# A change to a kernel

A Trainium2 kernel in raw Bass. Each change is traced through the code before it is run; then its result is given, and at the end why.

## The inputs

From the reference program:

~~~python
kernel_name = 'mk_decoder_preln_d1_seqx_r8_c2bf46'
~~~

The reference program's inputs, by name, type and shape:

~~~text
x: float32 [64, 64, 256]
ctx_2048: float32 [64, 64, 256]
L0_attn_wqkv: float32 [768, 256]
L0_attn_wg: float32 [256, 256]
L0_attn_wo: float32 [256, 256]
L0_attn_gn_weight: float32 [4]
L0_attn_gn_bias: float32 [4]
L0_xattn_Wq: float32 [256, 256]
L0_xattn_bq: float32 [256]
L0_xattn_Wk: float32 [256, 256]
L0_xattn_bk: float32 [256]
L0_xattn_Wv: float32 [256, 256]
L0_xattn_bv: float32 [256]
L0_xattn_Wo: float32 [256, 256]
L0_xattn_bo: float32 [256]
L0_ffn_w_gate: float32 [16, 256]
L0_ffn_wg: float32 [16, 256, 176]
L0_ffn_wu: float32 [16, 256, 176]
L0_ffn_wd: float32 [16, 176, 256]
L0_ffn_sg: float32 [256, 352]
L0_ffn_su: float32 [256, 352]
L0_ffn_sd: float32 [352, 256]
~~~

## The kernel

This version passes the check below. Parts that the changes do not touch are left out, as marked.

~~~python
from collections import namedtuple
from contextlib import ExitStack
import numpy as np
import concourse.bass as bass
from concourse import mybir
F32 = mybir.dt.float32
BF16 = mybir.dt.bfloat16
I32 = mybir.dt.int32
U32 = mybir.dt.uint32
ALU = mybir.AluOpType
ACT = mybir.ActivationFunctionType
AX_X = mybir.AxisListType.X
P = 128
BATCH, SEQ, D = 64, 64, 256
TOKENS = BATCH * SEQ
NT = TOKENS // P
KC = D // P
RH, RD = 4, 64
ROT = RD // 2
XH, XD = 16, 16
E, TOPK, INNER = 16, 4, 176
HI = INNER // 2
SH = 2 * INNER
SHC = [(0, 128), (128, 128), (256, 96)]
# ... lines 25 to 38 left out
def tile_at(n, c):
    return Tile(2 * n + c, n + c // 2, c % 2)
def constants():
# ... lines 42 to 46 left out
    scale = base[None, :] ** ((t - SEQ // 2) / f(512.0))[:, None]
    scale = np.concatenate([scale, scale], axis=-1)
# ... lines 49 to 57 left out
    decay = np.stack([np.where(own, g ** np.maximum(lag, 0).astype(f), f(0)) for g in gamma], axis=1)
# ... lines 59 to 75 left out
def build(nc, io, out, rows_dram):
    with ExitStack() as ctx:
        def sb(name, shape, dt=F32):
            return ctx.enter_context(nc.sbuf_tensor(name, shape, dt))
# ... lines 80 to 84 left out
        w_o = sb("w_o", [P, KC, D])
# ... lines 86 to 89 left out
        w_sg = sb("w_sg", [P, KC, SH])
        w_su = sb("w_su", [P, KC, SH])
        w_sd = sb("w_sd", [P, len(SHC), D])
# ... lines 93 to 96 left out
        ident = sb("ident", [P, P])
        head_mean = sb("head_mean", [P, P])
        before_f = sb("before_f", [P, P])
        before = sb("before", [P, P], BF16)
        ones = sb("ones", [P, P], BF16)
        small = sb("small", [P, 64])
        expert_no, region0, minus_half, eye3 = small[:, 0:16], small[:, 16:32], small[:, 32:36], small[0:3, 36:39]
# ... lines 104 to 113 left out
        xin = pair("xin", [P, D])
        ctx_t = pair("ctx_t", [P, KC, P])
        x1 = pair("x1", [P, D])
        x2 = pair("x2", [P, D])
        xn1 = sb("xn1", [P, D])
        xn2 = sb("xn2", [P, D])
        row3 = pair("row3", [P, RW])
        xn3 = [r[:, 0:D] for r in row3]
        token_no = sb("token_no", [P, NT])
        stats = [sb(f"stats{s}", [P, 6]) for s in range(3)]
# ... lines 124 to 129 stand in the diff
        cos_part = sb("cos_part", [P, 2, P])
        sin_part = sb("sin_part", [P, 2, P])
        qk_rot = sb("qk_rot", [P, 2, P])
        k_pass = sb("k_pass", [P, P])
        q_rot = sb("q_rot", [P, RH, P])
# ... lines 135 to 141 stand in the diff
        gvar = sb("gvar", [P, 4])
        grstd = sb("grstd", [P, 4])
        gscale = sb("gscale", [P, 4])
        gshift = sb("gshift", [P, 4])
# ... lines 146 to 153 left out
        my = sb("my", [P, KC, P])
# ... lines 155 to 164 left out
        attn_n = sb("attn_n", [P, D])
        attn_t = sb("attn_t", [P, KC, P])
# ... lines 167 to 180 left out
        sh_a = sb("sh_a", [P, len(SHC), P])
        x3 = pair("x3", [P, D])
# ... lines 183 to 193 left out
        def carve(t, widths):
            flat, lists, at = t[:, :, :].rearrange("p a b -> p (a b)"), [], 0
            for number, cols in widths:
                lists.append([flat[:, at + q * cols:at + (q + 1) * cols] for q in range(number)])
                at += number * cols
# ... lines 199 to 205 left out
        tile_tmp = sb("tile_tmp", [P, NET])
        two = sb("two", [P, 1])
        bank = [ctx.enter_context(nc.psum_tensor(f"bank{b}", [P, 512], F32)) for b in range(8)]
# ... lines 209 to 220 stand in the diff
        xin_in = [sem(f"xin_in{p}") for p in range(2)]
        ctx_in = [sem(f"ctx_in{p}") for p in range(2)]
        scat_done = [sem(f"scat_done{p}") for p in range(2)]
        xe_in = [sem(f"xe_in{b}") for b in range(XB)]
        x3_done = [sem(f"x3_done{p}") for p in range(2)]
# ... lines 226 to 233 left out
        def stage_tiles(n, c):
            peeled = type(n) is int
            return [tile_at(n, c - s) if not peeled or 0 <= c - s < NT else None for s in range(STAGES)]
        def through(n, c, s):
            t = tile_at(n, c - s).t + 1
            return min(max(t, 0), NT) if type(n) is int else t
        def at(T, op, *more):
            if T:
                op(T, *more)
        def past(eng, s, v):
            if type(v) is int and v <= 0:
                return
            eng.wait_ge(s, v)
        def alone(eng, s, v):
            if type(v) is int and v <= 0:
                return
            eng.wait_ge(s, v)
            eng.sem_inc(S["passed"], 1)
# ... lines 252 to 259 left out
        def _(sp):
            def load_x(T):
                past(sp, S["x1_out"], T.t - 1)
                sp.dma_start(xin[T.p][:, :], io["x"][bass.ds(T.t * P, P), :]).then_inc(xin_in[T.p], 16)
            def load_ctx(T):
# ... lines 265 to 278 left out
            for dst, src in ((w_xq, "w_xq"), (w_xkv, "w_xkv"), (w_xo, "w_xo"), (w_route, "w_route"), (w_sg, "w_sg"), (w_su, "w_su")):
                sp.dma_start(flat(dst[:, :, :]), io[src]).then_inc(S["weights_in"], 16)
            for j, (r0, rows) in enumerate(SHC):
                sp.dma_start(w_sd[0:rows, j, :], io["w_sd"][r0:r0 + rows, :]).then_inc(S["weights_in"], 16)
# ... lines 283 to 291 left out
            def store_x3(T):
                sp.wait_ge(S["xall_out"], T.t + 1)
                sp.dma_start(out[bass.ds(T.t * P, P), :], x3[T.p][:, :]).then_inc(x3_done[T.p], 16)
# ... lines 295 to 303 stand in the diff
                if peeled and LOOPS <= c - LOOP0 - 2 * LOOPS + LOOPS < E:
                    load_expert(c - LOOP0 - LOOPS)
            steps(sp, step)
            for p in range(2):
                sp.wait_ge(scat_done[p], 16 * TOPK * NT // 2)
# ... lines 309 to 323 left out
            for p in range(2):
                sp.wait_ge(x3_done[p], 16 * NT // 2)
        @block.gpsimd
        def _(pl):
            nc.gpsimd.memset(q_rot[:, :, :], 0.0)
            nc.gpsimd.memset(q_pass[:, :, :], 0.0)
# ... lines 330 to 338 stand in the diff
                past(pl, S["qrot_out"], T.t)
                nc.gpsimd.tensor_tensor(qk_rot[:, :, :], cos_part[:, :, :], sin_part[:, :, :], ALU.add
                                        ).then_inc(S["rot_out"], 1)
            def values(T, q):
                pl.wait_ge(S["prob_out"], T.t + 1)
                past(pl, S["attn_out"], QCH * T.t + q - 1)
# ... lines 345 to 347 left out
                nc.gpsimd.tensor_tensor(o, pr.unsqueeze(2).to_broadcast([P, QH, XD, XH]),
                                        vv.unsqueeze(1).to_broadcast([P, QH, XD, XH]), ALU.mult).then_inc(S["av_out"], 1)
            def tanh_part(T):
                pl.wait_ge(S["rec_out"], T.t + 1)
                past(pl, S["mish_out"], T.t)
                nc.gpsimd.tensor_tensor(th_g[:, :], n_g[:, :], rec_g[:, :], ALU.mult).then_inc(S["th_out"], 1)
            def group_affine(T):
                pl.wait_ge(S["gvar_out"], T.t + 1)
                past(pl, S["y_out"], T.t)
                nc.gpsimd.tensor_tensor(grstd[:, :], gvar[:, :], minus_half, ALU.pow).then_inc(S["pchain"], 1)
                pl.wait_ge(S["pchain"], 3 * T.t + 1)
                nc.gpsimd.tensor_tensor(gscale[:, :], grstd[:, :], gn_w[:, :], ALU.mult).then_inc(S["pchain"], 1)
                pl.wait_ge(S["pchain"], 3 * T.t + 2)
                nc.gpsimd.tensor_tensor(grstd[:, :], moments[:, 0:4], gscale[:, :], ALU.mult).then_inc(S["pchain"], 1)
                pl.wait_ge(S["pchain"], 3 * T.t + 3)
                nc.gpsimd.tensor_tensor(gshift[:, :], gn_b[:, :], grstd[:, :], ALU.subtract).then_inc(S["gaff_out"], 1)
            def gate(T):
                pl.wait_ge(S["y_out"], T.t + 1)
                pl.wait_ge(S["mish_out"], T.t + 1)
                nc.gpsimd.tensor_tensor(my[:, :, :], mish[:, :].rearrange("p (k t) -> p k t", k=KC), y_sb[:, :, :],
                                        ALU.mult).then_inc(S["my_out"], 1)
            def scatter(T):
                alone(pl, S["rows_out"], T.t + 1)
                for k in range(TOPK):
                    pl.indirect_dma_start(rows_dram, bass.IndirectOffsetOnAxis(ap=row_u[T.p][:, k:k + 1], axis=0),
# ... lines 373 to 390 stand in the diff
                alone(pl, xe_in[b], 16 * (turn + 1))
                nc.gpsimd.tensor_copy(token[b][:, :], xe[b][:, D + E:RW])
                nc.gpsimd.tensor_copy(weight[b][:, :], xe[b][:, bass.ds(e + D, 1)]).then_inc(S["meta_out"], 1)
            def add_rows(j, b):
                alone(pl, S["add_done"], 16 * j)
                alone(pl, S["ey_out"], j + 1)
                pl.indirect_dma_start(out, bass.IndirectOffsetOnAxis(ap=token[b][:, :], axis=0), ye[b % 2], None,
                                      compute_op=ALU.add).then_inc(S["add_done"], 16)
            pl.wait_ge(S["tab_out"], 1)
            pl.wait_ge(S["dump_in"], 16)
            for p in range(2):
                pl.wait_ge(x3_done[p], 16 * NT // 2)
# ... lines 403 to 412 left out
        def _(act):
            def copy_t(T, dst, ready, done):
                act.wait_ge(ready, T.t + 1)
                nc.scalar.activation(dst.rearrange("p a b -> p (a b)"), bank[0][:, 0:D], ACT.Copy).then_inc(done, 1)
            def kv_copy(T):
# ... lines 418 to 420 left out
            def route_exp(T):
                act.wait_ge(S["lmax_out"], T.t + 1)
                nc.scalar.activation(exp_l[:, :], bank[3][:, 0:E], ACT.Exp, bias=neg_max[:, 0:1],
                                     accum_out=sum_l[:, 0:1]).then_inc(S["expl_out"], 1)
            def value_copy(T):
# ... lines 426 to 428 left out
            def pass_copy(T):
# ... lines 430 to 434 left out
            def rot_copy(T):
                act.wait_ge(S["rot_out"], T.t + 1)
                for h in range(RH):
                    r = slice(ROT * h, ROT * h + ROT)
                    last = nc.scalar.activation(q_rot[r, h, :], qk_rot[r, 0, :], ACT.Copy)
                last.then_inc(S["qrot_out"], 1)
            def gate_exp(T):
                act.wait_ge(S["gm_out"], T.t + 1)
                past(act, S["ng_out"], T.t)
                nc.scalar.activation(e_g[:, :], gm[:, :], ACT.Exp).then_inc(S["eg_out"], 1)
            def gate_rec(T):
                act.wait_ge(S["ng_out"], T.t + 1)
                nc.scalar.activation(ln_g[:, :], n_g[:, :], ACT.Ln, bias=two[:, 0:1]).then_inc(S["achain"], 1)
                act.wait_ge(S["achain"], T.t + 1)
                past(act, S["th_out"], T.t)
                nc.scalar.activation(rec_g[:, :], ln_g[:, :], ACT.Exp, scale=-1.0).then_inc(S["rec_out"], 1)
            def shared_silu(T):
                act.wait_ge(S["sg_ps"], T.t + 1)
                past(act, S["sha_out"], T.t)
# ... lines 454 to 463 stand in the diff
                nc.scalar.activation(prob[T.p][:, :], score_sub[:, :], ACT.Exp).then_inc(S["prob_out"], 1)
            def group_norm(T):
                act.wait_ge(S["gaff_out"], T.t + 1)
                past(act, S["my_out"], T.t)
                for j in range(4):
                    last = nc.scalar.activation(
                        y_sb[:, j // 2, SEQ * (j % 2):SEQ * (j % 2) + SEQ], bank[6][:, SEQ * j:SEQ * j + SEQ],
                        ACT.Identity, bias=gshift[:, j:j + 1], scale=gscale[:, j:j + 1])
                last.then_inc(S["y_out"], 1)
            act.wait_ge(S["consts"], 1)
# ... lines 474 to 494 stand in the diff
                past(act, S["egu_ps"], j - 1)
                nc.scalar.activation(xeT[p].rearrange("p a b -> p (a b)"), bank[p][:, 0:D], ACT.Copy).then_inc(S["eT_sb"], 1)
            def silu(j, p):
                act.wait_ge(S["egu_ps"], j + 1)
                past(act, S["ea_out"], j - 1)
                nc.scalar.activation(he[p], bank[2 + p][:, 0:INNER], ACT.Silu).then_inc(S["eh_out"], 1)
            def weigh(j, b):
                act.wait_ge(S["ey_ps"], j + 1)
                act.wait_ge(S["meta_out"], j + 1)
                past(act, S["add_done"], 16 * (j - 1))
                nc.scalar.activation(ye[b % 2], bank[6 + b % 2][:, 0:D], ACT.Copy, scale=weight[b][:, 0:1]
# ... lines 506 to 516 left out
            groups(act, NET // XB - 1, lambda n, j, b: expert_step(n, j, b, first=type(j) is int and j == 0), XB)
            for b in range(XB):
                expert_step(NET // XB - 1, NET - XB + b, b, turn=b < XB - 2, up=b < XB - 1)
            weigh(NET - 1, XB - 1)
        @block.tensor
        def _(pe):
            pe.wait_ge(S["tables_in"], 16 * 10)
            pe.wait_ge(S["ret_weights_in"], 16 * 4)
# ... lines 525 to 532 stand in the diff
                    last = nc.tensor.transpose(bank[0][:, k * P:(k + 1) * P], src[:, k * P:(k + 1) * P], ident[:, :])
# ... lines 534 to 539 stand in the diff
                for k in range(KC):
                    mm(bank[5][:, 0:D], xT2[:, k, :], w_xq[:, k, :], start=(k == 0), stop=False)
                add_bias(bank[5][:, 0:D], 0, D, True).then_inc(S["q_ps"], 1)
            def keys_values(T):
                pe.wait_ge(ctx_in[T.p], 16 * (T.half + 1))
                for k in range(KC):
                    mm(bank[6][:, :], ctx_t[T.p][:, k, :], w_xkv[:, k, :], start=(k == 0), stop=False)
                add_bias(bank[6][:, :], D, 2 * D, True).then_inc(S["kv_ps"], 1)
            def logits(T):
                pe.wait_ge(S["xT3_sb"], T.t + 1)
                for k in range(KC):
                    last = mm(bank[3][:, 0:E], xT3[:, k, :], w_route[:, k, :], start=(k == 0), stop=(k == KC - 1))
                last.then_inc(S["logit_ps"], 1)
            def rot_in(T):
                pe.wait_ge(S["xT1_sb"], T.t + 1)
                for f in range(4):
                    for k in range(KC):
                        last = mm(bank[1][:, f * P:(f + 1) * P], w_qk[:, k, f, :], xT1[:, k, :], start=(k == 0), stop=(k == KC - 1))
                last.then_inc(S["qk_ps"], 1)
            def pass_in(T):
                for f in range(2):
                    for k in range(KC):
                        mm(bank[2][:, f * P:(f + 1) * P], w_qk[:, k, 4 + f, :], xT1[:, k, :], start=(k == 0), stop=(k == KC - 1))
                for k in range(KC):
                    last = mm(bank[2][:, D:2 * D], xT1[:, k, :], w_v[:, k, :], start=(k == 0), stop=(k == KC - 1))
                last.then_inc(S["pv_ps"], 1)
            def gate_in(T):
                past(pe, S["mish_out"], T.t)
                for f in range(KC):
                    for k in range(KC):
                        last = mm(bank[4][:, f * P:(f + 1) * P], w_g[:, k, f * P:(f + 1) * P], xT1[:, k, :],
                                  start=(k == 0), stop=(k == KC - 1))
                last.then_inc(S["g_ps"], 1)
            def cross_out(T):
# ... lines 574 to 580 stand in the diff
                mm(bank[3][:, E:2 * E], ones[:, :], chosen[:, :], start=True, stop=True).then_inc(S["rank_ps"], 1)
            def ret_scores(T):
                pe.wait_ge(S["qrot_out"], T.t + 1)
                pe.wait_ge(S["pass_out"], T.t + 1)
                mm(bank[3][:, :], qk_rot[:, 1, :], q_rot[:, :, :].rearrange("p h t -> p (h t)"), start=True, stop=False)
                mm(bank[3][:, :], k_pass[:, :], q_pass[:, :, :].rearrange("p h t -> p (h t)"), start=False,
                   stop=True).then_inc(S["sc_ps"], 1)
            def shared_in(T, w, b, done):
                pe.wait_ge(S["xT3_sb"], T.t + 1)
                for j, (r0, rows) in enumerate(SHC):
                    for k in range(KC):
                        last = mm(bank[b][0:rows, j * P:(j + 1) * P], w[:, k, r0:r0 + rows], xT3[:, k, :],
                                  start=(k == 0), stop=(k == KC - 1))
                last.then_inc(done, 1)
            def retain(T):
                pe.wait_ge(S["att_out"], T.t + 1)
                pe.wait_ge(S["v_out"], T.t + 1)
                for h in range(RH):
                    last = mm(bank[6][RD * (h % 2):RD * (h % 2) + RD, (h // 2) * P:(h // 2 + 1) * P],
                              v_sb[:, h * RD:(h + 1) * RD], att_t[:, h * P:(h + 1) * P], start=True, stop=True)
                last.then_inc(S["ret_ps"], 1)
            def group_moments(T):
                pe.wait_ge(S["sums_out"], T.t + 1)
                mm(bank[3][:, 0:8], head_mean[:, :], sums[:, :], start=True, stop=True).then_inc(S["stat_ps"], 1)
# ... lines 605 to 674 stand in the diff
            pe.wait_ge(S["tab_out"], 1)
            def e_turn(j, turn, b):
                p = b % 2
                pe.wait_ge(xe_in[b], 16 * (turn + 1))
                past(pe, S["eT_sb"], j - 1)
                for k in range(KC):
                    last = nc.tensor.transpose(bank[p][:, k * P:(k + 1) * P], xe[b][:, k * P:(k + 1) * P], ident[:, :])
                last.then_inc(S["eT_ps"], 1)
            def expert_of(j):
                return pe.value_load(table[0:1, 0, bass.ds(j, 1)], min_val=0, max_val=E - 1)
            def e_up(j, e, p):
                pe.wait_ge(S["eT_sb"], j + 1)
                past(pe, S["ea_out"], j - 1)
                for k in range(KC):
                    last = mm(bank[2 + p][:, 0:2 * INNER], xeT[p][:, k, :],
                              w_gu[:, bass.ds(e, 1), k, :].rearrange("p e n -> p (e n)"), start=(k == 0), stop=(k == KC - 1))
                last.then_inc(S["egu_ps"], 1)
            def e_turn2(j, p):
                pe.wait_ge(S["ea_out"], j + 1)
                past(pe, S["eaT_sb"], j - 1)
                for k in range(2):
                    last = nc.tensor.transpose(bank[4 + p][0:HI, k * P:(k + 1) * P], ae[p][:, k * HI:(k + 1) * HI], ident[:, :])
                last.then_inc(S["eaT_ps"], 1)
            def e_down(j, e, p):
                pe.wait_ge(S["eaT_sb"], j + 1)
                past(pe, S["ey_out"], j - 1)
                for k in range(2):
                    last = mm(bank[6 + p][:, 0:D], aeT[p][:, k, :],
# ... lines 703 to 729 left out
        def _(dve):
# ... lines 731 to 744 left out
            link(v.scalar_tensor_tensor(out=bias_r[:, :], in0=bias_mid[:, :], scalar=eye3[:, 1:2], in1=bias_r[:, :],
                                        op0=ALU.mult, op1=ALU.add))
            link(v.scalar_tensor_tensor(out=bias_parts[:, :], in0=bias_lo[:, :], scalar=eye3[:, 2:3], in1=bias_r[:, :],
                                        op0=ALU.mult, op1=ALU.add))
# ... lines 749 to 753 left out
            v.tensor_copy(padding[:, D + E:RW], small[:, 57:58]).then_inc(S["padding_out"], 1)
            v.memset(chosen[:, :], 0.0).then_inc(S["prep"], 1)
            ch = {k: sem(f"chain_{k}") for k in ("ln1", "ln2", "ln3", "gn", "top", "rows", "soft")}
# ... lines 757 to 784 stand in the diff
                    dve.wait_ge(S["kv_out"], T.t + 1)
                past(dve, S["score_out"], QCH * T.t + q - 1)
                qq = bank[5][:, q * QH * XD:(q + 1) * QH * XD].rearrange("p (h d) -> p h d", d=XD)
                kk = kv[T.p][:, 0:D].rearrange("p (g d) -> p g d", d=XD)
                v.tensor_tensor(prod[:, q % 2, :].rearrange("p (h g d) -> p h g d", h=QH, g=XH),
                                qq.unsqueeze(2).to_broadcast([P, QH, XH, XD]),
                                kk.unsqueeze(1).to_broadcast([P, QH, XH, XD]), ALU.mult).then_inc(S["prod_out"], 1)
            def q_sum(T, q):
# ... lines 793 to 796 left out
            def soft_max(T):
                dve.wait_ge(S["score_out"], QCH * (T.t + 1))
                s3 = scores[:, :].rearrange("p (h g) -> p h g", g=XH)
                v.tensor_reduce(score_max[:, :], s3, AX_X, ALU.max).then_inc(ch["soft"], 1)
# ... lines 801 to 804 left out
            def soft_sum(T):
# ... lines 806 to 810 left out
            def a_sum(T, q):
# ... lines 812 to 815 left out
            def a_norm(T):
# ... lines 817 to 822 left out
            def rotate(T):
# ... lines 824 to 827 left out
                v.tensor_tensor(sin_part[:, :, :], b3[:, 2:4, :], rot_tab[:, 2:4, :], ALU.mult).then_inc(S["rot_parts"], 1)
            def gate_min(T):
                dve.wait_ge(S["g_ps"], T.t + 1)
                past(dve, S["eg_out"], T.t)
                v.tensor_scalar(gm[:, :], bank[4][:, 0:D], 18.0, None, ALU.min).then_inc(S["gm_out"], 1)
            def gate_n(T):
                dve.wait_ge(S["eg_out"], T.t + 1)
                past(dve, S["th_out"], T.t)
                v.scalar_tensor_tensor(out=n_g[:, :], in0=e_g[:, :], scalar=2.0, in1=e_g[:, :], op0=ALU.add,
                                       op1=ALU.mult).then_inc(S["ng_out"], 1)
            def gate_mish(T):
                dve.wait_ge(S["th_out"], T.t + 1)
                past(dve, S["my_out"], T.t)
                v.tensor_tensor(mish[:, :], bank[4][:, 0:D], th_g[:, :], ALU.mult).then_inc(S["mish_out"], 1)
# ... lines 842 to 852 stand in the diff
                past(dve, S["gaff_out"], T.t)
                v.tensor_copy(moments[:, :], bank[3][:, 0:8]).then_inc(c, 1)
                dve.wait_ge(c, 2 * T.t + 1)
                v.scalar_tensor_tensor(out=neg_msq[:, :], in0=moments[:, 0:4], scalar=-1.0, in1=moments[:, 0:4],
                                       op0=ALU.mult, op1=ALU.mult).then_inc(c, 1)
# ... lines 858 to 869 stand in the diff
            def route_top(T):
                c = ch["top"]
                prob_l = row3[T.p][:, D:D + E]
                dve.wait_ge(S["expl_out"], T.t + 1)
                v.reciprocal(rec_l[:, :], sum_l[:, :]).then_inc(c, 1)
                dve.wait_ge(c, 6 * T.t + 1)
                v.tensor_scalar(prob_l, exp_l[:, :], rec_l[:, 0:1], None, ALU.mult).then_inc(c, 1)
                v.tensor_copy(row3[T.p][:, D + E:RW], token_no[:, bass.ds(T.t, 1)]).then_inc(c, 1)
                alone(dve, c, 6 * T.t + 3)
# ... lines 879 to 882 left out
                v.tensor_tensor(pick[:, :, :], expert_no.unsqueeze(1).to_broadcast([P, TOPK, E]),
                                idx8[:, 0:TOPK].unsqueeze(2).to_broadcast([P, TOPK, E]), ALU.is_equal).then_inc(c, 1)
# ... lines 885 to 888 left out
            def route_rows(T):
                c = ch["rows"]
                dve.wait_ge(S["rank_ps"], T.t + 1)
                v.tensor_tensor(row_of[:, :], bank[3][:, 0:E], row_base[:, :], ALU.add).then_inc(c, 1)
                dve.wait_ge(c, 4 * T.t + 1)
                v.tensor_tensor(row_base[:, :], bank[3][:, E:2 * E], row_base[:, :], ALU.add).then_inc(c, 1)
                v.tensor_tensor(pick_row[:, :, :], pick[:, :, :], row_of[:, :].unsqueeze(1).to_broadcast([P, TOPK, E]),
                                ALU.mult).then_inc(c, 1)
                dve.wait_ge(c, 4 * T.t + 3)
                v.tensor_reduce(row_f[:, :], pick_row[:, :, :], AX_X, ALU.add).then_inc(c, 1)
                past(dve, scat_done[T.p], 16 * TOPK * T.half)
                dve.wait_ge(c, 4 * T.t + 4)
                v.tensor_copy(row_u[T.p][:, :], row_f[:, :]).then_inc(S["rows_out"], 1)
            def shared_mul(T):
                dve.wait_ge(S["shs_out"], T.t + 1)
                dve.wait_ge(S["su_ps"], T.t + 1)
# ... lines 905 to 950 stand in the diff
            link(v.tensor_tensor(cnt[:, 0:E], row_base[:, :], region0, ALU.subtract))
            link(v.memset(cnt[:, E:E + 1], 0.0))
            link(v.tensor_scalar(cnt[:, :], cnt[:, :], float(P - 1), None, ALU.add))
# ... lines 954 to 957 left out
            link(v.tensor_tensor_scan(cum[:, :], row0[:, :], cnt[:, :], 0.0, ALU.mult, ALU.add))
            link(v.tensor_tensor(cnt[:, :], cum[:, :], cnt[:, :], ALU.subtract))
            link(v.tensor_scalar(row0[:, :], small[:, 40:40 + NX], float(REG), None, ALU.mult))
# ... lines 961 to 1032 left out
~~~

## The check

Each version is built for the chip and then run in the instruction-level simulator with its race detector on. The run must end, and the outputs must be finite and agree with the reference within bounds. A version can fail by a data race, a semaphore race, a deadlock, NaN or inf, wrong values, a read of memory that it has not written, or a refusal by the build. The simulator fills memory that was never written with NaN and refuses most reads of bytes that still belong to an earlier tile. The race detector takes semaphore waits and drains, with what follows from them, as order. Queue order serves between TensorE's matmuls and transposes, except in the row-tile case below; on another engine it does not order a compute instruction's write after an earlier compute instruction's read, whatever the distance. It also counts as data races, when nothing orders them, two engines on one PSUM bank and 32-partition quadrant, reads included; two matmuls from different row tiles of one tiling mode into one bank and quadrant; and two Pool instructions in which different Q7 cores both read or both write the same 16 partitions, the cores being counted from each operand's start partition. A wait on an engine's compute instruction covers its earlier compute instructions. Most reads of SBUF or PSUM bytes last written under another tensor's name are refused, padding included.

## Change 1, to the kernel above

~~~diff
--- before.py
+++ after.py
@@ -124,6 +124,7 @@
         mv = [sb(f"mv{s}", [P, 2]) for s in range(3)]
         var_eps = [sb(f"var_eps{s}", [P, 1]) for s in range(3)]
         rstd = [sb(f"rstd{s}", [P, 1]) for s in range(3)]
+        ln_bias = [sb(f"ln_bias{s}", [P, 1]) for s in range(3)]
         xT1 = sb("xT1", [P, KC, P])
         xT2 = sb("xT2", [P, KC, P])
         xT3 = sb("xT3", [P, KC, P])
@@ -135,7 +136,7 @@
         q_pass = sb("q_pass", [P, RH, P])
         v_sb = sb("v_sb", [P, D])
         att_t = sb("att_t", [P, RH * P])
-        ret_sq = sb("ret_sq", [P, D])
+        ret_terms = sb("ret_terms", [P, 2, D])
         sums = sb("sums", [P, 8])
         moments = sb("moments", [P, 8])
         neg_msq = sb("neg_msq", [P, 4])
@@ -209,12 +210,12 @@
         names = """passed tables_in ret_weights_in weights_in bias_in consts prep
             ln1_var ln1_rstd ln1_out ln2_var ln2_rstd ln2_out ln3_var ln3_rstd ln3_out
             xT1_ps xT1_sb xT2_ps xT2_sb xT3_ps xT3_sb
-            qk_ps pv_ps g_ps rot_parts rot_out qrot_out pass_out v_out sc_ps att_out ret_ps sq_out sums_out stat_ps
+            qk_ps pv_ps g_ps rot_parts rot_out qrot_out pass_out v_out sc_ps att_out ret_ps sums_out stat_ps
             gvar_out gaff_out y_out gm_out eg_out ng_out rec_out th_out mish_out my_out wo_ps x1_out
             q_ps kv_ps kv_out prod_out score_out sub_out prob_out psum_out prec_out
             av_out attn_out attnn_out aT_ps aT_sb xo_ps x2_out
             logit_ps expl_out lmax_out top_out chosen_out rank_ps rows_out
-            sg_ps su_ps shs_out sha_out shd_ps xall_out chain pchain achain
+            sg_ps su_ps shs_out sha_out shd_ps xall_out chain pchain achain ln_chain0 ln_chain1 ln_chain2
             expert_w0 tail_out tab_out padding_in padding_out fill_out meta_out add_done dump_in
             eT_ps eT_sb egu_ps eh_out ea_out eaT_ps eaT_sb ey_ps ey_out""".split()
         S = {n: sem(n) for n in names}
@@ -295,9 +296,9 @@
             def step(n, c):
                 peeled = type(n) is int
                 T = stage_tiles(n, c)
-                if not peeled or c + 1 < NT:
-                    load_x(tile_at(n, c + 1))
-                at(T[0], load_ctx)
+                if not peeled or c > 0:
+                    at(T[0], load_x)
+                at(T[1], load_ctx)
                 at(T[4], store_x3)
                 if not peeled and c == LOOP0:
                     load_expert(n)
@@ -330,9 +331,14 @@
             nc.gpsimd.memset(padding[:, :], 0.0).then_inc(S["padding_in"], 1)
             nc.gpsimd.memset(ones[:, :], 1.0).then_inc(S["consts"], 1)
             pl.wait_ge(S["tables_in"], 16 * 10)
-            def rstd_of(T, s, ready, done):
+            def ln_scale(T, s, ready, done, used):
                 pl.wait_ge(ready, T.t + 1)
-                nc.gpsimd.tensor_tensor(rstd[s][:, :], var_eps[s][:, :], minus_half[:, 0:1], ALU.pow).then_inc(done, 1)
+                past(pl, used, T.t)
+                nc.gpsimd.tensor_tensor(rstd[s][:, :], var_eps[s][:, :], minus_half[:, 0:1], ALU.pow
+                                        ).then_inc(S[f"ln_chain{s}"], 1)
+                alone(pl, S[f"ln_chain{s}"], T.t + 1)
+                nc.gpsimd.tensor_scalar(ln_bias[s][:, :], mv[s][:, 0:1], rstd[s][:, 0:1], -1.0, ALU.mult, ALU.mult
+                                        ).then_inc(done, 1)
             def rot_sum(T):
                 pl.wait_ge(S["rot_parts"], T.t + 1)
                 past(pl, S["sc_ps"], T.t)
@@ -373,18 +379,18 @@
                                           row3[T.p][:, :], None).then_inc(scat_done[T.p], 16)
             def step(n, c):
                 T = stage_tiles(n, c)
+                at(T[1], rot_sum)
+                at(T[3], values, 0)
+                at(T[2], ln_scale, 1, S["ln2_var"], S["ln2_rstd"], S["ln2_out"])
+                at(T[3], values, 1)
+                at(T[3], values, 2)
+                at(T[0], ln_scale, 0, S["ln1_var"], S["ln1_rstd"], S["ln1_out"])
+                at(T[3], values, 3)
                 at(T[1], tanh_part)
-                at(T[3], rstd_of, 2, S["ln3_var"], S["ln3_rstd"])
+                at(T[4], scatter)
                 at(T[1], group_affine)
+                at(T[3], ln_scale, 2, S["ln3_var"], S["ln3_rstd"], S["ln3_out"])
                 at(T[1], gate)
-                at(T[0], rstd_of, 0, S["ln1_var"], S["ln1_rstd"])
-                at(T[2], values, 0)
-                at(T[1], rstd_of, 1, S["ln2_var"], S["ln2_rstd"])
-                at(T[2], values, 1)
-                at(T[2], values, 2)
-                at(T[0], rot_sum)
-                at(T[2], values, 3)
-                at(T[4], scatter)
             steps(pl, step)
             def row_meta(j, turn, b):
                 e = pl.value_load(table[0:1, 0, bass.ds(j, 1)], min_val=0, max_val=E - 1)
@@ -454,10 +460,40 @@
                 nc.scalar.activation(sh_s[:, 0:2, :], bank[1][:, 0:2 * P].rearrange("p (a b) -> p a b", a=2), ACT.Silu)
                 nc.scalar.activation(sh_s[0:96, 2, :], bank[1][0:96, 2 * P:3 * P], ACT.Silu).then_inc(S["shs_out"], 1)
                 nc.scalar.preload_act_table_set("natural_log_exp_and_others")
-            def square(T):
+            def group_sums(T):
                 act.wait_ge(S["ret_ps"], T.t + 1)
-                past(act, S["sums_out"], T.t)
-                nc.scalar.activation(ret_sq[:, :], bank[6][:, 0:D], ACT.Square).then_inc(S["sq_out"], 1)
+                past(act, S["stat_ps"], T.t)
+                for k, f in enumerate((ACT.Copy, ACT.Square)):
+                    for j in range(4):
+                        cols = slice(SEQ * j, SEQ * j + SEQ)
+                        last = nc.scalar.activation(ret_terms[:, k, cols], bank[6][:, cols], f,
+                                                    accum_out=sums[:, 4 * k + j:4 * k + j + 1])
+                last.then_inc(S["sums_out"], 1)
+            def normalise(T, s, src, dst):
+                act.wait_ge(S[f"ln{s + 1}_rstd"], T.t + 1)
+                nc.scalar.activation(dst, src, ACT.Identity, bias=ln_bias[s][:, 0:1], scale=rstd[s][:, 0:1]
+                                     ).then_inc(S[f"ln{s + 1}_out"], 1)
+            def ln1_out(T):
+                past(act, S["xT1_ps"], T.t)
+                normalise(T, 0, xin[T.p][:, :], xn1[:, :])
+            def ln2_out(T):
+                past(act, S["xT2_ps"], T.t)
+                normalise(T, 1, x1[T.p][:, :], xn2[:, :])
+            def ln3_out(T):
+                past(act, scat_done[T.p], 16 * TOPK * T.half)
+                normalise(T, 2, x2[T.p][:, :], xn3[T.p])
+            def residual1(T):
+                act.wait_ge(S["wo_ps"], T.t + 1)
+                past(act, S["xo_ps"], T.t - 1)
+                nc.scalar.activation(x1[T.p][:, :], bank[7][:, 0:D], ACT.Copy).then_inc(S["x1_out"], 1)
+            def residual2(T):
+                act.wait_ge(S["xo_ps"], T.t + 1)
+                past(act, S["shd_ps"], T.t - 1)
+                nc.scalar.activation(x2[T.p][:, :], bank[7][:, 0:D], ACT.Copy).then_inc(S["x2_out"], 1)
+            def residual3(T):
+                act.wait_ge(S["shd_ps"], T.t + 1)
+                past(act, x3_done[T.p], 16 * T.half)
+                nc.scalar.activation(x3[T.p][:, :], bank[7][:, 0:D], ACT.Copy).then_inc(S["xall_out"], 1)
             def soft_exp(T):
                 act.wait_ge(S["sub_out"], T.t + 1)
                 past(act, S["av_out"], QCH * (T.t - 1))
@@ -474,21 +510,27 @@
             nc.scalar.preload_act_table_set("natural_log_exp_and_others")
             def step(n, c):
                 T = stage_tiles(n, c)
+                at(T[4], route_exp)
+                at(T[4], shared_silu)
+                at(T[2], residual1)
+                at(T[2], ln2_out)
+                at(T[2], copy_t, xT2[:, :, :], S["xT2_ps"], S["xT2_sb"])
+                at(T[1], gate_rec)
+                at(T[2], kv_copy)
+                at(T[1], rot_copy)
+                at(T[1], value_copy)
+                at(T[1], pass_copy)
+                at(T[4], residual3)
+                at(T[0], ln1_out)
+                at(T[1], group_sums)
+                at(T[3], copy_t, attn_t[:, :, :], S["aT_ps"], S["aT_sb"])
+                at(T[0], copy_t, xT1[:, :, :], S["xT1_ps"], S["xT1_sb"])
+                at(T[3], residual2)
                 at(T[1], group_norm)
+                at(T[3], ln3_out)
                 at(T[3], copy_t, xT3[:, :, :], S["xT3_ps"], S["xT3_sb"])
                 at(T[2], soft_exp)
-                at(T[3], shared_silu)
-                at(T[0], copy_t, xT1[:, :, :], S["xT1_ps"], S["xT1_sb"])
-                at(T[3], route_exp)
-                at(T[1], copy_t, xT2[:, :, :], S["xT2_ps"], S["xT2_sb"])
-                at(T[1], kv_copy)
-                at(T[0], value_copy)
-                at(T[0], pass_copy)
-                at(T[0], rot_copy)
                 at(T[0], gate_exp)
-                at(T[2], copy_t, attn_t[:, :, :], S["aT_ps"], S["aT_sb"])
-                at(T[0], gate_rec)
-                at(T[0], square)
             steps(act, step)
             def xT_out(j, p):
                 act.wait_ge(S["eT_ps"], j + 1)
@@ -525,8 +567,9 @@
             pe.wait_ge(S["prep"], 1)
             mm = nc.tensor.matmul
             def bank_free(n, *users):
-                for s, v in users if type(n) is int else users[:1]:
-                    past(pe, s, v)
+                for user in users if type(n) is int else users[:1]:
+                    for s, v in user:
+                        past(pe, s, v)
             def turn(T, src, ready, done):
                 pe.wait_ge(ready, T.t + 1)
                 for k in range(KC):
@@ -534,6 +577,8 @@
                 last.then_inc(done, 1)
             def add_bias(dst, c0, cols, stop):
                 return mm(dst, ones[0:3, :], bias_parts[:, c0:c0 + cols], start=False, stop=stop)
+            def add_rows(dst, x):
+                return mm(dst, ident[:, :], x[:, :], start=False, stop=True)
             def queries(T):
                 pe.wait_ge(S["xT2_sb"], T.t + 1)
                 past(pe, S["prod_out"], QCH * T.t)
@@ -574,7 +619,8 @@
                 pe.wait_ge(S["aT_sb"], T.t + 1)
                 for k in range(KC):
                     mm(bank[7][:, 0:D], attn_t[:, k, :], w_xo[:, k, :], start=(k == 0), stop=False)
-                add_bias(bank[7][:, 0:D], 3 * D, D, True).then_inc(S["xo_ps"], 1)
+                add_bias(bank[7][:, 0:D], 3 * D, D, False)
+                add_rows(bank[7][:, 0:D], x1[T.p]).then_inc(S["xo_ps"], 1)
             def ranks(T):
                 pe.wait_ge(S["chosen_out"], T.t + 1)
                 mm(bank[3][:, 0:E], before[:, :], chosen[:, :], start=True, stop=True)
@@ -605,70 +651,69 @@
             def shared_out(T):
                 pe.wait_ge(S["sha_out"], T.t + 1)
                 for j, (r0, rows) in enumerate(SHC):
-                    last = mm(bank[7][:, 0:D], sh_a[0:rows, j, :], w_sd[0:rows, j, :], start=(j == 0), stop=(j == len(SHC) - 1))
-                last.then_inc(S["shd_ps"], 1)
+                    mm(bank[7][:, 0:D], sh_a[0:rows, j, :], w_sd[0:rows, j, :], start=(j == 0), stop=False)
+                add_rows(bank[7][:, 0:D], x2[T.p]).then_inc(S["shd_ps"], 1)
             def ret_out(T):
                 pe.wait_ge(S["my_out"], T.t + 1)
                 for k in range(KC):
-                    last = mm(bank[7][:, 0:D], my[:, k, :], w_o[:, k, :], start=(k == 0), stop=(k == KC - 1))
-                last.then_inc(S["wo_ps"], 1)
+                    mm(bank[7][:, 0:D], my[:, k, :], w_o[:, k, :], start=(k == 0), stop=False)
+                add_rows(bank[7][:, 0:D], xin[T.p]).then_inc(S["wo_ps"], 1)
             def step(n, c):
                 T = stage_tiles(n, c)
-                if type(n) is int and c == 1:
+                if type(n) is int and c == 2:
                     pe.wait_ge(S["weights_in"], 16 * 9)
-                def read(name, stage, this_step=False):
-                    return S[name], through(n, c if this_step else c - 1, stage)
+                def read(names, stage, this_step=False):
+                    return [(S[name], through(n, c if this_step else c - 1, stage)) for name in names.split()]
+                if T[2]:
+                    bank_free(n, read("y_out", 1), read("kv_out", 2))
+                    keys_values(T[2])
+                if T[4]:
+                    bank_free(n, read("expl_out", 3), read("gvar_out", 1), read("att_out", 1), read("rows_out", 4))
+                    ranks(T[4])
+                    bank_free(n, read("pass_out", 1), read("sha_out", 4))
+                    shared_in(T[4], w_su, 2, S["su_ps"])
+                if T[2]:
+                    bank_free(n, read("xT3_sb", 3), read("xT1_sb", 0), read("aT_sb", 3), read("xT2_sb", 2))
+                    turn(T[2], xn2, S["ln2_out"], S["xT2_ps"])
+                    queries(T[2])
+                if T[1]:
+                    bank_free(n, read("sha_out", 4, True), read("pass_out", 1))
+                    pass_in(T[1])
+                if T[4]:
+                    bank_free(n, read("x1_out ln2_var", 1), read("x2_out ln3_var", 3), read("xall_out", 4))
+                    shared_out(T[4])
+                if T[1]:
+                    bank_free(n, read("rows_out", 4, True), read("expl_out", 3), read("gvar_out", 1), read("att_out", 1))
+                    ret_scores(T[1])
+                    bank_free(n, read("kv_out", 2, True), read("y_out", 1))
+                    retain(T[1])
                 if T[3]:
-                    bank_free(n, read("xall_out", 3), read("x1_out", 1), read("x2_out", 3))
+                    bank_free(n, read("xT2_sb", 2, True), read("xT3_sb", 3), read("xT1_sb", 0), read("aT_sb", 3))
+                    turn(T[3], attn_n, S["attnn_out"], S["aT_ps"])
+                if T[1]:
+                    bank_free(n, read("att_out", 1, True), read("rows_out", 4, True), read("expl_out", 3), read("gvar_out", 1))
+                    group_moments(T[1])
+                if T[0]:
+                    bank_free(n, read("aT_sb", 3, True), read("xT2_sb", 2, True), read("xT3_sb", 3), read("xT1_sb", 0))
+                    turn(T[0], xn1, S["ln1_out"], S["xT1_ps"])
+                if T[3]:
+                    bank_free(n, read("xall_out", 4, True), read("x1_out ln2_var", 1), read("x2_out ln3_var", 3))
                     cross_out(T[3])
+                if T[0]:
+                    bank_free(n, read("shs_out", 3), read("rot_parts", 0))
+                    rot_in(T[0])
+                    gate_in(T[0])
+                if T[3]:
+                    bank_free(n, read("xT1_sb", 0, True), read("aT_sb", 3, True), read("xT2_sb", 2, True), read("xT3_sb", 3))
+                    turn(T[3], xn3[T[3].p], S["ln3_out"], S["xT3_ps"])
                 if T[1]:
-                    bank_free(n, read("att_out", 0), read("rows_out", 4), read("expl_out", 3), read("gvar_out", 1))
-                    group_moments(T[1])
-                if T[3]:
-                    bank_free(n, read("aT_sb", 2), read("xT2_sb", 1), read("xT1_sb", 0), read("xT3_sb", 3))
-                    turn(T[3], xn3[T[3].p], S["ln3_out"], S["xT3_ps"])
-                    bank_free(n, read("rot_parts", 0), read("shs_out", 3))
-                    shared_in(T[3], w_sg, 1, S["sg_ps"])
-                if T[0]:
-                    bank_free(n, read("xT3_sb", 3, True), read("aT_sb", 2), read("xT2_sb", 1), read("xT1_sb", 0))
-                    turn(T[0], xn1, S["ln1_out"], S["xT1_ps"])
-                if T[1]:
-                    bank_free(n, read("x2_out", 3, True), read("xall_out", 3), read("x1_out", 1))
+                    bank_free(n, read("x2_out ln3_var", 3, True), read("xall_out", 4, True), read("x1_out ln2_var", 1))
                     ret_out(T[1])
                 if T[3]:
-                    bank_free(n, read("pass_out", 0), read("sha_out", 3))
-                    shared_in(T[3], w_su, 2, S["su_ps"])
-                    bank_free(n, read("gvar_out", 1, True), read("att_out", 0), read("rows_out", 4), read("expl_out", 3))
+                    bank_free(n, read("gvar_out", 1, True), read("att_out", 1, True), read("rows_out", 4, True), read("expl_out", 3))
                     logits(T[3])
-                if T[1]:
-                    bank_free(n, read("y_out", 0), read("kv_out", 1))
-                    keys_values(T[1])
-                if T[4]:
-                    bank_free(n, read("expl_out", 3, True), read("gvar_out", 1, True), read("att_out", 0), read("rows_out", 4))
-                    ranks(T[4])
-                if T[0]:
-                    bank_free(n, read("shs_out", 3, True), read("rot_parts", 0))
-                    rot_in(T[0])
-                if T[1]:
-                    bank_free(n, read("xT1_sb", 0, True), read("xT3_sb", 3, True), read("aT_sb", 2), read("xT2_sb", 1))
-                    turn(T[1], xn2, S["ln2_out"], S["xT2_ps"])
-                    queries(T[1])
-                if T[0]:
-                    bank_free(n, read("sha_out", 3, True), read("pass_out", 0))
-                    pass_in(T[0])
-                if T[3]:
-                    bank_free(n, read("x1_out", 1, True), read("x2_out", 3, True), read("xall_out", 3))
-                    shared_out(T[3])
-                if T[0]:
-                    gate_in(T[0])
-                    bank_free(n, read("rows_out", 4, True), read("expl_out", 3, True), read("gvar_out", 1, True), read("att_out", 0))
-                    ret_scores(T[0])
-                if T[2]:
-                    bank_free(n, read("xT2_sb", 1, True), read("xT1_sb", 0, True), read("xT3_sb", 3, True), read("aT_sb", 2))
-                    turn(T[2], attn_n, S["attnn_out"], S["aT_ps"])
-                if T[0]:
-                    bank_free(n, read("kv_out", 1, True), read("y_out", 0))
-                    retain(T[0])
+                    bank_free(n, read("rot_parts", 0, True), read("shs_out", 3))
+                    shared_in(T[3], w_sg, 1, S["sg_ps"])
             steps(pe, step)
             pe.wait_ge(S["expert_w0"], 2 * 16 * E)
             pe.wait_ge(S["xall_out"], NT)
@@ -757,28 +802,20 @@
             def ln_stats(s, src, done, name, T):
                 c = ch[name]
                 v.bn_stats(stats[s][:, :], src).then_inc(c, 1)
+                alone(dve, S[f"{name}_rstd"], T.t)
                 alone(dve, c, 2 * T.t + 1)
                 v.bn_aggr(mv[s][:, :], stats[s][:, :]).then_inc(c, 1)
                 dve.wait_ge(c, 2 * T.t + 2)
                 v.tensor_scalar(var_eps[s][:, :], mv[s][:, 1:2], EPS, None, ALU.add).then_inc(done, 1)
-            def ln_out(T, s, src, dst, ready, done):
-                dve.wait_ge(ready, T.t + 1)
-                v.tensor_scalar(dst, src, mv[s][:, 0:1], rstd[s][:, 0:1], ALU.subtract, ALU.mult).then_inc(done, 1)
             def ln1_in(T):
                 alone(dve, xin_in[T.p], 16 * (T.half + 1))
                 ln_stats(0, xin[T.p][:, :], S["ln1_var"], "ln1", T)
-            def ln1_out(T):
-                ln_out(T, 0, xin[T.p][:, :], xn1[:, :], S["ln1_rstd"], S["ln1_out"])
-            def ln2_out(T):
-                ln_out(T, 1, x1[T.p][:, :], xn2[:, :], S["ln2_rstd"], S["ln2_out"])
-            def ln3_out(T):
-                past(dve, scat_done[T.p], 16 * TOPK * T.half)
-                ln_out(T, 2, x2[T.p][:, :], xn3[T.p][:, :], S["ln3_rstd"], S["ln3_out"])
-            def residual1(T):
+            def ln2_in(T):
                 dve.wait_ge(S["wo_ps"], T.t + 1)
-                v.tensor_tensor(x1[T.p][:, :], bank[7][:, 0:D], xin[T.p][:, :], ALU.add).then_inc(S["x1_out"], 1)
-                dve.wait_ge(S["x1_out"], T.t + 1)
-                ln_stats(1, x1[T.p][:, :], S["ln2_var"], "ln2", T)
+                ln_stats(1, bank[7][:, 0:D], S["ln2_var"], "ln2", T)
+            def ln3_in(T):
+                dve.wait_ge(S["xo_ps"], T.t + 1)
+                ln_stats(2, bank[7][:, 0:D], S["ln3_var"], "ln3", T)
             def q_prod(T, q):
                 if q == 0:
                     dve.wait_ge(S["q_ps"], T.t + 1)
@@ -842,11 +879,6 @@
             def decay(T):
                 dve.wait_ge(S["sc_ps"], T.t + 1)
                 v.tensor_tensor(att_t[:, :], bank[3][:, :], decay_tab[:, :], ALU.mult).then_inc(S["att_out"], 1)
-            def ret_sums(T):
-                dve.wait_ge(S["sq_out"], T.t + 1)
-                v.tensor_reduce(sums[:, 0:4], bank[6][:, 0:D].rearrange("p (a s) -> p a s", s=SEQ), AX_X, ALU.add)
-                v.tensor_reduce(sums[:, 4:8], ret_sq[:, :].rearrange("p (a s) -> p a s", s=SEQ), AX_X, ALU.add
-                                ).then_inc(S["sums_out"], 1)
             def ret_var(T):
                 c = ch["gn"]
                 dve.wait_ge(S["stat_ps"], T.t + 1)
@@ -858,12 +890,6 @@
                 dve.wait_ge(c, 2 * T.t + 2)
                 v.scalar_tensor_tensor(out=gvar[:, :], in0=moments[:, 4:8], scalar=EPS, in1=neg_msq[:, :],
                                        op0=ALU.add, op1=ALU.add).then_inc(S["gvar_out"], 1)
-            def residual2(T):
-                dve.wait_ge(S["xo_ps"], T.t + 1)
-                v.tensor_tensor(x2[T.p][:, :], bank[7][:, 0:D], x1[T.p][:, :], ALU.add).then_inc(S["x2_out"], 1)
-            def ln3_in(T):
-                dve.wait_ge(S["x2_out"], T.t + 1)
-                ln_stats(2, x2[T.p][:, :], S["ln3_var"], "ln3", T)
             def route_max(T):
                 dve.wait_ge(S["logit_ps"], T.t + 1)
                 v.tensor_reduce(neg_max[:, :], bank[3][:, 0:E], AX_X, ALU.max, negate=True).then_inc(S["lmax_out"], 1)
@@ -905,46 +931,36 @@
                 v.tensor_tensor(sh_a[:, 0:2, :], bank[2][:, 0:2 * P].rearrange("p (a b) -> p a b", a=2), sh_s[:, 0:2, :], ALU.mult)
                 v.tensor_tensor(sh_a[0:96, 2, :], bank[2][0:96, 2 * P:3 * P], sh_s[0:96, 2, :], ALU.mult
                                 ).then_inc(S["sha_out"], 1)
-            def residual3(T):
-                dve.wait_ge(S["shd_ps"], T.t + 1)
-                past(dve, x3_done[T.p], 16 * T.half)
-                v.tensor_tensor(x3[T.p][:, :], bank[7][:, 0:D], x2[T.p][:, :], ALU.add).then_inc(S["xall_out"], 1)
             def step(n, c):
                 T = stage_tiles(n, c)
+                at(T[2], ln2_in)
+                at(T[1], gate_n)
+                at(T[4], route_top)
+                at(T[3], soft_sum)
+                at(T[3], a_sum, 0)
+                at(T[4], route_rows)
+                at(T[4], shared_mul)
+                at(T[0], ln1_in)
+                at(T[3], a_sum, 1)
+                at(T[2], q_prod, 0)
+                at(T[2], q_prod, 1)
+                at(T[3], a_sum, 2)
+                at(T[2], q_sum, 0)
+                at(T[1], decay)
+                at(T[3], a_sum, 3)
                 at(T[2], q_prod, 2)
-                at(T[1], ret_sums)
-                at(T[3], residual2)
-                at(T[3], ln3_in)
+                at(T[3], a_norm)
                 at(T[2], q_sum, 1)
                 at(T[1], ret_var)
                 at(T[2], q_sum, 2)
                 at(T[1], gate_mish)
-                at(T[3], ln3_out)
+                at(T[3], ln3_in)
                 at(T[2], q_prod, 3)
-                at(T[0], ln1_in)
+                at(T[0], rotate)
                 at(T[2], q_sum, 3)
-                at(T[0], ln1_out)
                 at(T[2], soft_max)
-                at(T[4], route_top)
-                at(T[1], residual1)
+                at(T[0], gate_min)
                 at(T[3], route_max)
-                at(T[2], soft_sum)
-                at(T[2], a_sum, 0)
-                at(T[3], shared_mul)
-                at(T[1], ln2_out)
-                at(T[4], route_rows)
-                at(T[0], rotate)
-                at(T[2], a_sum, 1)
-                at(T[1], q_prod, 0)
-                at(T[1], q_prod, 1)
-                at(T[2], a_sum, 2)
-                at(T[1], q_sum, 0)
-                at(T[2], a_sum, 3)
-                at(T[0], gate_min)
-                at(T[2], a_norm)
-                at(T[0], decay)
-                at(T[0], gate_n)
-                at(T[3], residual3)
             steps(dve, step)
             dve.wait_ge(S["rows_out"], NT)
             v.tensor_copy(tail_i[0:1, :], row_base[0:1, :]).then_inc(S["tail_out"], 1)
~~~

### Trace

1. The diff, in order.
 - Buffers: `ln_bias` (three [P,1]) is added; `ret_sq` [P,D] becomes `ret_terms` [P,2,D].
 - Semaphores: `sq_out` goes; `ln_chain0` to `ln_chain2` come.
 - SP: `load_x` moves to T[0] of its own step, `load_ctx` to T[1].
 - Pool: `rstd_of` becomes `ln_scale` (`rstd`, `ln_bias`); step reordered.
 - ACT: `square` becomes `group_sums` (bank 6, `ret_terms`, `sums`); it gains `normalise`, `ln1_out` to `ln3_out` and `residual1` to `residual3` (bank 7 to `x1`, `x2`, `x3`); step reordered.
 - PE: `bank_free` takes lists; `add_rows` adds `xin`, `x1`, `x2` into bank 7 through `ident`; step reordered, with stages shifted.
 - DVE: `ln_stats` gains a wait; `ln2_in` and `ln3_in` read bank 7; the residuals, the normalisations and `ret_sums` leave; step reordered.

2. Buffers. `ret_terms` adds 1 KiB per partition and `ln_bias` a few bytes; the whole sum cannot be formed, as allocations are left out. `ret_terms` is written only by ACT and never read. Its rewrite for the next tile follows `past(act, S["stat_ps"], T.t)`; that count comes from `group_moments`, which waited for `sums_out` of the earlier tile. Closed.

3. SP. For tile 2, `past(sp, S["x1_out"], T.t - 1)` waits for 1, so `residual1` of tile 0 is done. It waited for `wo_ps`, hence PE's `add_rows(bank[7][:, 0:D], xin[T.p])` is done, and the earlier ACT read in `ln1_out` is covered. The DVE statistics precede `ln1_out` through `ln1_rstd`. `residual1` of tile 0 runs in step 2, early in ACT's order, after PE's `ret_out` of step 1, so no wait cycle arises. For tile 31 the wait is 30, met in step 31. The preload of tile 0 is in left-out lines.

4. Pool `ln_scale`. Tile 0: `ln1_var` reaches 1, `rstd` is written, `ln_chain0` reaches 1, `alone` passes, and `ln_bias` = mean·rstd·(−1). This gives x·rstd − mean·rstd, the right value. For tile 1, `past(pl, used, T.t)` waits for the reader of tile 0. `alone(dve, S[f"{name}_rstd"], T.t)` holds back `mv` and `var_eps` until Pool has read them; `done` sits on the second Pool instruction and covers the first. All operands are SBUF. Closed.

5. DVE `row3`. Does `route_top` lose the `scat_done` wait that the DVE version of `ln3_out` gave it? It waits for `expl_out`, an ACT increment of the same tile. ACT passed `past(act, scat_done[T.p], ...)` in `ln3_out` before that. Order follows.

6. `group_sums`. Copy and Square read bank 6, in four 64-column slices each, and `accum_out` fills `sums[:, 0:8]`. `group_moments` waits for `sums_out`; the increment is on the last of eight. Rewriting `sums` for the next tile waits for `stat_ps`. `group_norm` is the next reader of bank 6 and also on ACT. Closed.

7. PE bank hand-over. Bank 0 goes xT2, aT, xT1, xT3 in a step, and each first user names the preceding copy, with xT3 of the step before at the wrap. Bank 3 goes ranks, scores, moments, logits, with `rows_out`, `att_out`, `gvar_out`, `expl_out` waited in turn. Bank 7 goes shared_out, cross_out, ret_out. `shared_out` waits for `read("x1_out ln2_var", 1)`: at c=10 that is through(9, stage 1), tile 8, count 9, the tile `ret_out` wrote in step 9. So PE does not overwrite bank 7 while either reader runs.

8. SBUF operands across steps. xT1 is read by `pass_in` one step later; ACT's next copy waits for `xT1_ps`, which PE raises after `pass_in`, and a wait covers earlier PE work. xT3 is read by `shared_in` with `w_su` one step later, also ahead of the next xT3 turn. Closed.

9. Deadlock. In a middle step: DVE `route_rows` and `shared_mul` come before `decay`; PE's `ret_scores` waits for `rows_out`; `retain` waits for `kv_out` and `att_out`; ACT reaches `group_sums` after `kv_copy`, `value_copy` and `pass_copy`. `ln3_in` waits for `xo_ps`, behind `residual3` and `aT_sb`, both placed earlier. Pool `ln_scale` 2 follows `group_affine`, fed by `ret_var`, which precedes `ln3_in`. No cycle shows.

10. Step 7 left two readers of bank 7. Is anything holding them apart? ACT: `act.wait_ge(S["wo_ps"], T.t + 1)`, `past(act, S["xo_ps"], T.t - 1)`, then `nc.scalar.activation(x1[T.p][:, :], bank[7][:, 0:D], ACT.Copy)`. DVE: `dve.wait_ge(S["wo_ps"], T.t + 1)`, then `v.bn_stats(stats[s][:, :], src)` with src `bank[7][:, 0:D]`. For tile 0 both wait for `wo_ps` ≥ 1 and nothing else that concerns the other; `past` skips −1. ACT does not wait for `ln2_var` before its copy, and DVE does not wait for `x1_out`. Work earlier on ACT (`route_exp`, `shared_silu`) depends on earlier steps only, and `ln2_in` leads the DVE step. `alone(dve, S["ln2_rstd"], T.t)` stands after `bn_stats` and concerns the previous tile. So both reads cover all four quadrants of bank 7 unordered. The Trainium skill's page on PSUM counts ScalarE-read with VectorE-read on one bank and quadrant as a collision.

11. The second pair is alike: `residual2` waits for `xo_ps`, and `ln3_in` waits for `xo_ps` and reads the same bank. Here too neither waits for the other.

12. Same-engine read after write on ACT: `residual1` writes `x1`, then `ln2_out` reads it, waiting for this tile's `ln2_rstd` and, before that, only for the previous tile's `xT2_ps`. That chain is Pool from DVE from bank 7, and never includes `x1_out`. The Trainium skill's VectorE page measures such a read stale on DVE and on a ScalarE accumulator operand. `ln3_out` on `x2` is the same. This is a second possible race, of less certain weight than step 10.

13. Weighing: counts, slots and queue orders hold, and the arithmetic stays the same. The unordered ACT and DVE reads of bank 7 exist on every schedule from tile 0 on, and the check counts reads too. The forecast is a data race on bank 7 between `residual1` and the `bn_stats` of `ln2_in`, with the unwaited `x1` read behind it.

Verdict before the run: it fails with a data race (chance of passing: 4 in 100).

### Result

The version failed with a data race.

~~~text
PsumBankConflict: PSUM bank conflict (core 0): Activation READ(bank7) and the earlier DVE READ(bank7) both use PSUM bank 7, partitions 0-31, and nothing orders them: the earlier instruction is DVE instruction #32 and engine Activation is only synchronized with DVE instructions through #31.
Prior Instruction I-4844 : DVE BNStats wait:S[wo_ps]>=1 out=[dt.float32@stats1_set:[[6, 128], [1, 6]]] in=[dt.float32@bank7_set:[[512, 128], [1, 256]]]  update:S[chain_ln2]++1
Current Instruction I-1787 : ACT Activation wait:S[wo_ps]>=1 out=[dt.float32@x10_set:[[256, 128], [1, 256]]] in=[dt.float32@bank7_set:[[512, 128], [1, 256]], 0, 1, 0] func=ActivationFunctionType.Copy  update:S[x1_out]++1
~~~

## Trying a fix

Step 10 found this: the message's DVE BNStats #32 is `ln2_in`, its Activation Copy into `x10` is `residual1`, and both wait only for `wo_ps` ≥ 1. Step 11's `ln3_in` pair is alike. Making DVE wait for `x1_out` and `x2_out` also closes step 12's reads.

~~~diff
--- before.py
+++ after.py
@@ -812,8 +812,8 @@
                 ln_stats(0, xin[T.p][:, :], S["ln1_var"], "ln1", T)
             def ln2_in(T):
-                dve.wait_ge(S["wo_ps"], T.t + 1)
+                dve.wait_ge(S["x1_out"], T.t + 1)
                 ln_stats(1, bank[7][:, 0:D], S["ln2_var"], "ln2", T)
             def ln3_in(T):
-                dve.wait_ge(S["xo_ps"], T.t + 1)
+                dve.wait_ge(S["x2_out"], T.t + 1)
                 ln_stats(2, bank[7][:, 0:D], S["ln3_var"], "ln3", T)
             def q_prod(T, q):
~~~

Each ACT copy has waited for PE, so `x1_out` and `x2_out` order DVE after both the matmuls and the ACT read. Through `ln2_rstd` and `ln3_rstd` they also order the later ACT reads of `x1` and `x2`. The new risk is a wait cycle: `residual1` needs only earlier DVE steps, and the work before `residual2` needs DVE lines ahead of `ln3_in`. No space is added. A fault in left-out lines remains possible. Chance of passing: 84 in 100.

The patched version passed the check.

The pass bears out the cause: with ACT's copy ahead of the statistics, nothing is reported on either pair; it was not run on a chip. The two hunks were not tested apart. The patch cures the fault and keeps the change; it gives up only DVE's freedom to read bank 7 first. Waiting for `ln2_var` in `residual1` would order the bank too, but not step 12's read of `x1`.

## Why change 1 failed

The rule that decides, from the check's text and the Trainium skill's PSUM page: two engines on one bank and quadrant conflict where nothing orders them, reads included. Before the change `residual1` was a DVE instruction, and the statistics read `x1` in SBUF after `x1_out`. A chip would be harmed when the reads overlap: that page measures ScalarE-read with VectorE-read raising `PSUM_COLLISION` and mostly returning wrong data.

The trace in hindsight. Step 10 decided it, and the run printed its pair. The recounted numbers hold: 1 KiB growth in step 2, waits of 1 and 30 in step 3, eight accumulations in step 6, count 9 for tile 8 in step 7.

Step 11's `x2` pair follows from the code but was not reported; the message names one pair only. Step 12's unwaited `x1` and `x2` reads on ACT were likewise not reported. The patched version lacks both: its statistics wait for `x1_out` or `x2_out`, so `ln2_rstd` and `ln3_rstd` now follow the copies. It still reads bank 7 on DVE, so PE's next write of bank 7 must still be ordered after that read, as `ln2_var` and `ln3_var` in `bank_free` state.

Step 2's space total and step 3's preload of tile 0 rested on left-out lines, and both were said to be so. Step 13's "the arithmetic stays the same" holds only up to rounding: the normalisation becomes x·rstd + `ln_bias`, and the residual is added in PSUM by a matmul; the patched version passed the check's bounds with both.

To carry over. When a change gives a PSUM bank and quadrant a second reader on another engine, look for a wait, or a chain of waits, that orders one read after the other: sharing the producer's semaphore, and making the next writer wait for both, leaves the two reads unordered.
